# A change to a kernel

A Trainium2 kernel in raw Bass. Each change is traced through the code before it is run; then its result is given, and at the end why.

## The inputs

From the reference program:

~~~python
kernel_name = 'mk_xattn_seq_d2_seqx_r8_3f2e01'
~~~

The reference program's inputs, by name, type and shape:

~~~text
x: float32 [4, 256, 128]
ctx_768: float32 [4, 256, 96]
L0_xattn_Wq1: float32 [128, 1024]
L0_xattn_Wk1: float32 [128, 1024]
L0_xattn_Wv1: float32 [128, 1024]
L0_xattn_Wo1: float32 [1024, 128]
L0_xattn_bo1: float32 [128]
L0_xattn_Wq2: float32 [128, 1024]
L0_xattn_Wk2: float32 [96, 1024]
L0_xattn_Wv2: float32 [96, 1024]
L0_xattn_Wo2: float32 [1024, 128]
L0_xattn_bo2: float32 [128]
L0_xattn_Wp: float32 [128, 1024]
L0_xattn_bp: float32 [1024]
L0_xattn_W2: float32 [512, 128]
L0_xattn_b2: float32 [128]
L0_xattn_g1: float32 [128]
L0_xattn_be1: float32 [128]
L0_xattn_g2: float32 [128]
L0_xattn_be2: float32 [128]
L0_xattn_g3: float32 [128]
L0_xattn_be3: float32 [128]
L1_xattn_ln1_g: float32 [128]
L1_xattn_ln1_b: float32 [128]
L1_xattn_ln2_g: float32 [128]
L1_xattn_ln2_b: float32 [128]
L1_xattn_ln3_g: float32 [128]
L1_xattn_ln3_b: float32 [128]
L1_xattn_q1_w: float32 [128, 128]
L1_xattn_k1_w: float32 [128, 128]
L1_xattn_v1_w: float32 [128, 128]
L1_xattn_o1_w: float32 [128, 128]
L1_xattn_o1_b: float32 [128]
L1_xattn_q2_w: float32 [128, 128]
L1_xattn_k2_w: float32 [128, 96]
L1_xattn_v2_w: float32 [128, 96]
L1_xattn_o2_w: float32 [128, 128]
L1_xattn_o2_b: float32 [128]
L1_xattn_ff1_w: float32 [1024, 128]
L1_xattn_ff1_b: float32 [1024]
L1_xattn_ff2_w: float32 [128, 512]
L1_xattn_ff2_b: float32 [128]
~~~

## The kernel

This version passes the check below. Parts that the changes do not touch are left out, as marked.

~~~python
from contextlib import ExitStack
import numpy as np
import concourse.bass as bass
from concourse import mybir
F32 = mybir.dt.float32
F32R = mybir.dt.float32r
ALU = mybir.AluOpType
ACT = mybir.ActivationFunctionType
AX = mybir.AxisListType
NB, T, D, C, H = 4, 256, 128, 96, 16
DH0, DH1 = 64, 8
NCH = 4
EPS = 1e-5
LEVELS = 255.0
ROUND = 12582912.0
NS, NG, NP, RING = 3, 3, 8, 12
UNITS = 4 * NB
PAIRS = H // 2
L1W = ["q1", "k1", "v1", "o1", "q2", "o2", "k2", "v2"]
FULL = 6
SPLIT = {"q1": 0, "k1": 1, "q2": 2, "k2": 3}
def make_plan():
    plan = []
    def merge(main, side):
        n = max(len(main), 1)
        items = [(8.0 * i / n, 0, i, s) for i, s in enumerate(main)]
        items += [(pos, 1, i, s) for i, (pos, s) in enumerate(side)]
        plan.extend(s for *_, s in sorted(items, key=lambda x: x[:3]))
    def attention_inputs(u, side):
        if u >= UNITS:
            return
        if u < 8:
            for m in range(4):
                side += [(0.45 + 2 * m, ("k", u, m)), (0.95 + 2 * m, ("q", u, m))]
            side += [(2 * (i // 4) + (2.1, 2.7, 3.2, 3.5)[i % 4], ("smax", u, i)) for i in range(12)]
            side.append((5.95, ("mT", u, 0)))
            side += [(4.3, ("v", u, 0)), (6.3, ("v", u, 1))]
        elif u == 8:
            side += [(4.4 + 0.2 * i, ("smax", u, i)) for i in range(8)]
            side.append((6.1, ("mT", u, 0)))
            side.append((2.0, ("v", u, 0)))
        else:
            first, step = {9: (2.4, 0.25), 10: (1.0, 0.38)}.get(u, (0.2, 0.43))
            side += [(first + step * i, ("smax", u, i)) for i in range(16)]
            side.append((max(4.6, first + step * 9), ("mT", u, 0)))
            side.append((7.9, ("mT", u, 1)))
            side.append((1.0, ("v", u, 0)))
    def rest_of_inputs(u, side):
        if u <= 8:
            if u < 8:
                side += [((0.1, 0.7, 1.2, 1.5)[i % 4], ("smax", u, i)) for i in range(12, 16)]
            else:
                side += [(1.0 + 0.15 * (i - 8), ("smax", u, i)) for i in range(8, 16)]
            side.append((1.8 if u < 8 else 2.3, ("mT", u, 1)))
        if u < 8:
            side += [(0.4, ("v", u, 2)), (2.5, ("v", u, 3))]
    plan += [("ln", 0, 0), ("wsplit", 0, 1), ("xh", 0, 0), ("wsplit", 0, 0), ("hT", 0, 0), ("kpad", 0, 0)]
    plan += [("k", 0, 0), ("q", 0, 0), ("k", 0, 1), ("q", 0, 1), ("wsplit", 0, 2), ("ln", 0, 1), ("k", 0, 2), ("q", 0, 2)]
    plan += [("smax", 0, i) for i in range(4)] + [("xh", 0, 1), ("v", 0, 0)]
    plan += [("smax", 0, i) for i in range(4, 8)] + [("mT", 0, 0), ("hT", 0, 1), ("k", 0, 3), ("q", 0, 3), ("v", 0, 1)]
    plan += [("smax", 0, 8), ("smax", 0, 9), ("st", 0, 0), ("smax", 0, 10), ("st", 0, 1), ("smax", 0, 11)]
    for u in range(UNITS + 1):
        main, side = [], []
        if u < UNITS:
            for p in range(PAIRS):
                for jc in range(2):
                    if p + 1 < PAIRS:
                        main.append(("st", u, 2 * p + 2 + jc))
                    elif u + 1 < UNITS:
                        main.append(("st", u + 1, jc))
                if p == 0 and 1 <= u <= 8:
                    main.append(("L", u - 1, PAIRS - 1))
                elif p % 2 == 0 and 1 <= p and u < 8:
                    main.append(("L", u, p - 1))
                if u < 8:
                    main.append(("pv", u, p))
                elif p % 2:
                    main.append(("pv", u, p))
        if u < 2:
            side += [(2.7, ("ln", 0, u + 2)), (3.6, ("xh", 0, u + 2)), (4.7, ("hT", 0, u + 2))]
        rest_of_inputs(u, side)
        if u == 0:
            side += [(0.9, ("csplit", 0, 0)), (2.0, ("load", 1, 0))]
        if u == 1:
            side += [(1.2 + 2.0 * k, ("wsplit", 1, k)) for k in range(3)]
        if u == 2:
            side.append((2.0, ("load", 2, 0)))
        if u == 3:
            side += [(2.7, ("wsplit", 2, 0)), (2.8, ("load", 3, 0)), (6.3, ("qstat", 0, 0))]
        if u == 4:
            side += [(0.1, ("qscal", 0, 0)), (5.4, ("load", 5, 0))]
        if u in (4, 5):
            side += [((0.4, 2.4, 5.7, 7.0)[k], ("qw", 0, 4 * (u - 4) + k)) for k in range(4)]
        if u == 5:
            side.append((7.8, ("qsplit", 0, 0)))
        if u == 7:
            side.append((2.7, ("load", 4, 0)))
        if u == 9:
            side += [(1.0, ("qstat", 1, 0)), (3.0, ("qscal", 1, 0))]
        if u in (10, 11, 12):
            side += [((0.2, 1.4, 5.7, 7.0)[k], ("qw", 1, 4 * (u - 10) + k)) for k in range(4)]
        if u == 13:
            side.append((2.0, ("qsplit", 1, 0)))
        if 6 <= u <= 13:
            side.append((5.4 if u < 8 else 4.2 if u < 10 else 1.3, ("qk", u + 2, 0)))
        if u == 7:
            side += [(3.2, ("stack", 8, 0)), (6.6, ("stack", 8, 1)), (6.7, ("stack", 9, 2))]
        if 8 <= u <= 13:
            side.append((5.0 if u < 10 else 4.1, ("stack", u + 2, 0)))
        if 9 <= u <= 14:
            side.append((0.05, ("stack", u + 1, 1)))
        attention_inputs(u + 1, side)
        c = u - 1
        if 0 <= c < 8:
            side += [(0.7, ("rcp", c, 0)), (1.5, ("rread", c, 0)), (4.5, ("wo", c, 0))]
            k = 1 + c // 4
            side += [(4.9, ("ln", k, c % 4)), (5.6, ("xh", k, c % 4)), (6.5, ("hT", k, c % 4))]
        elif 8 <= c < UNITS:
            side += [(0.8, ("uT", c, 0)), (1.2, ("uT", c, 1)), (1.8, ("oT", c, 0)), (2.4, ("wo", c, 0))]
            k = 2 + c // 4
            at = 3.5 if u == 9 else 2.7
            side += [(at, ("ln", k, c % 4)), (at + 0.8, ("xh", k, c % 4)), (at + 2.0, ("hT", k, c % 4))]
        for layer, first, start in ((0, 6, 0.4), (1, 13, 5.4)):
            b = u - first
            if 0 <= b < NB:
                f = 4 * layer + b
                side += [(start + 0.01 * c4, ("ff1", f, c4)) for c4 in range(NCH)] + [(start + 1.4, ("ff2", f, 0))]
                if layer == 0:
                    at, gap = (2.1, 0.9) if u < 8 else (1.9, 0.7)
                    side += [(at, ("ln", 3, b)), (at + gap, ("xh", 3, b)), (at + 2 * gap, ("hT", 3, b))]
                else:
                    side.append((7.7, ("out", b, 0)))
        merge(main, side)
    return plan
GENERAL = {"q", "k", "smax", "mT", "v", "wo", "hT", "ff1", "ff2", "qk", "uT", "oT"}
def build(nc, x_in, ctx_in, w3_in, wo_in, wp_in, w2_in, l1_in, ff1_in, ff2_in, cols_in, rows_in, out):
    plan = make_plan()
    order, uses, n_of = {}, {}, {}
    in_bank, turn, banks = [0] * (NG + 1), 0, NG
    for s in plan:
        order[s] = n_of.get(s[0], 0)
        n_of[s[0]] = order[s] + 1
        if s[0] in GENERAL:
            k = turn % banks
            turn += 1
            uses[s] = (k, in_bank[k])
            in_bank[k] += 1
        elif s == ("rcp", 2 * NB - 1, 0):
            banks, turn = NG + 1, NG
    ctx = ExitStack()
    with ctx:
        def sb(name, shape, dt=F32, scope=ctx):
            return scope.enter_context(nc.sbuf_tensor(name, shape, dt))
        def sem(name):
            return ctx.enter_context(nc.semaphore(name))
        x = sb("x", [D, 2 * NB, D])
        hh = sb("h_hi", [D, NB, T], F32R)
        hl = sb("h_lo", [D, NB, T], F32R)
        hf = sb("h_full", [D, T])
        chi = sb("ctx_hi", [C, NB * T], F32R)
        clo = sb("ctx_lo", [C, NB * T], F32R)
        Q1, Q2, K1, K2 = (sb(n, [D, H, T], F32R) for n in ("q_hi_lo", "q_hi_max", "k_hi_hi", "k_lo_one"))
        QS, KS = [Q1, Q2], [K1, K2]
        V = sb("v", [D, 2, H * DH0])
        Pr = [sb(f"p{i}", [D, 2 * T]) for i in range(NP)]
        U = sb("u", [D, RING, T])
        R = sb("r", [D, PAIRS, T])
        Rc = sb("r_rows", [D, T])
        Wo = sb("wo", [D, PAIRS, D])
        stage = sb("stage", [D, 3, 1024])
        V1 = [w.rearrange("p (j h r) -> p j h r", j=2, h=H) for w in (stage[:, 2, :], V[:, 0, :])]
# ... lines 172 to 197 left out
        early = ExitStack()
        W3.append([sb("wqkv1_hi", [D, 3, 1024], F32R, early), sb("wqkv1_lo", [D, 3, 1024], F32R, early)])
        early.close()
        F1 = stage[:, 0, :]
        Wf.append([sb("ff1_hi", [D, 1024], F32R), sb("ff1_lo", [D, 1024], F32R)])
        W2[1] = sb("w2_1", [D, NCH, D])
        cf = sb("ctx_full", [C, NB * T])
        on = sb("o_norm", [D, 2, D])
        oT = sb("o_t", [D, T])
        r_dram = [nc.dram_tensor(f"r_scratch{i}", [H, T], F32).ap() for i in range(2)]
        qk_dram = [nc.dram_tensor(f"qk_scratch{i}", [2, 2, DH1, H, T], F32).ap() for i in range(2)]
        pad_dram = nc.dram_tensor("pad_scratch", [2, 1, H, T], F32).ap()
        ps = [ctx.enter_context(nc.psum_tensor(f"bank{i}", [D, 512], F32)) for i in range(8)]
        SB, UB, LB, GB = ps[0:NS], ps[NS], ps[NS + 1], ps[NS + 2:8] + [ps[NS + 1]]
        g_ready = [sem(f"g_ready{i}") for i in range(NG + 1)]
        g_free = [sem(f"g_free{i}") for i in range(NG + 1)]
        hi_done = sem("hi_done")
        st_done = sem("st_done")
# ... lines 216 to 220 left out
        r_put, r_got = sem("r_put"), sem("r_got")
        norm_done = sem("norm_done")
        ln_stats, ln_rstd = sem("ln_stats"), sem("ln_rstd")
        ln_applied, xb_done = sem("ln_applied"), sem("xb_done")
# ... lines 225 to 247 left out
        out_done = sem("out_done")
        hT_steps = [s for s in plan if s[0] == "hT"]
        ff1_steps = [s for s in plan if s[0] == "ff1"]
        def filled(eng, s):
            k, n = uses[s]
            eng.wait_ge(g_ready[k], n + 1)
        def emptied(eng, s):
            k, n = uses[s]
            eng.wait_ge(g_free[k], n + 1)
        def st_four(eng, u, m):
            eng.wait_ge(st_done, 16 * u + 4 * (m + 1))
        def st_half(eng, u, half):
            eng.wait_ge(st_done, 16 * u + 8 * (half + 1))
        def st_through(eng, u):
            eng.wait_ge(st_done, 16 * (u + 1))
        hi_count = {s: 0 for s in plan}
        run = 0
        for s in plan:
            if s[0] in ("q", "k", "hT", "ff1", "qk"):
                run += 2 if s[0] in ("q", "k") else 1
            hi_count[s] = run
        def u_index(u, p):
            return 8 * u + p if u < 8 else 64 + 4 * (u - 8) + p // 2
        def u_end(u):
            return 8 * (u + 1) if u < 8 else 64 + 4 * (u - 7)
        def unit_of(idx):
            return idx // 8 if idx < 64 else 8 + (idx - 64) // 4
        def released(eng, n):
            if n < 128:
                eng.wait_ge(p_used, n // 4 + 1)
            else:
                eng.wait_ge(u_ready, 64 + (n - 128) // 4 + 1)
        def wait_stacked(eng, u, half):
            k = half if ("stack", u, 0) in order else 1
            done = sum(1 for s in plan if s[0] == "stack" and s[1] <= u and (s[1] - u) % 2 == 0 and (s[2] > 0) == k)
            eng.wait_ge(stacked[u % 2][k], 64 * done)
        def kdim(a):
            return D if a % 2 == 0 else C
        def heads(m, odd):
            return slice(4 * m + odd, 4 * m + odd + 3, 2)
        ROWS = [slice(0, 64), slice(64, 128)]
        def view3(ap, n):
            return ap.rearrange("p (a b) -> p a b", a=n)
        def split_weight(eng, s):
            _, a, i = s
            eng.wait_ge(w_hi, order[s] + 1)
            if a < 2:
                r = D if i == 0 else kdim(a)
                hi, lo = (W3[a][k][0:r, i, :] for k in range(2))
                src = stage[0:r, i, :]
            else:
                hi, lo, src = Wf[0][0][:, :], Wf[0][1][:, :], stage[:, 0, :]
            eng.tensor_tensor(lo, src, hi.bitcast(F32), ALU.subtract).then_inc(w_lo[a > 0], 1)
        def split_done(eng, s):
            eng.wait_ge(w_lo[s[1] > 0], order[s] + 1 - 3 * (s[1] > 0))
        block = ctx.enter_context(nc.Block())
        @block.sync
        def _(sp):
            def load_attn(a):
                for k in (1, 0, 2):
                    r = D if k == 0 else kdim(a)
                    sp.dma_start(stage[0:r, k, :], w3_in[a][k]).then_inc(w3_loaded[k], 16)
            sp.dma_start(x[:, 0:2, :], x_in[:, 0:2, :]).then_inc(x_in_sem, 16)
            sp.dma_start(cols[:, :], cols_in).then_inc(cols_loaded, 16)
            load_attn(0)
            sp.dma_start(rows[:, :, :], rows_in.partition_broadcast(D)).then_inc(misc_in, 16)
            sp.dma_start(x[:, 2:8, :], x_in[:, 2:8, :]).then_inc(misc_in, 16)
            sp.dma_start(R[0:C, 0:4, :].rearrange("p a b -> p (a b)"), ctx_in).then_inc(c_in, 16)
            sp.dma_start(Wo[:, :, :], wo_in[0]).then_inc(wo_loaded, 16)
            for s in plan:
                name, u, i = s
                if name == "load":
                    if u == 1:
                        sp.wait_ge(w_lo[0], 3)
                        load_attn(1)
                    elif u == 2:
                        sp.wait_ge(w_lo[1], 3)
                        sp.dma_start(stage[:, 0, :], wp_in).then_inc(loaded[2], 16)
                        sp.dma_start(W2[0][:, :, :], w2_in).then_inc(loaded[2], 16)
                    elif u == 3:
                        filled(sp, ("k", 3, 3))
                        filled(sp, ("v", 3, 3))
                        sp.dma_start(L1[:, 0:FULL, :], l1_in[0]).then_inc(loaded[3], 16)
                        sp.dma_start(L1[0:C, FULL:8, :], l1_in[1]).then_inc(loaded[3], 16)
                    elif u == 5:
                        filled(sp, ("wo", 3, 0))
                        sp.dma_start(Wo[:, :, :], wo_in[1]).then_inc(wo_loaded, 16)
                    elif u == 4:
                        filled(sp, ("k", 7, 3))
                        filled(sp, ("v", 7, 3))
                        sp.wait_ge(w_lo[1], 4)
                        sp.dma_start(F1, ff1_in).then_inc(loaded[4], 16)
                        sp.dma_start(W2[1][:, :, :], ff2_in).then_inc(loaded[4], 16)
                        sp.dma_start(cf[:, :], ctx_in).then_inc(loaded[4], 16)
                elif name == "kpad":
                    sp.wait_ge(k_padded, 1)
                    for one in range(2):
                        for half in range(2):
                            sp.dma_start(pad_dram[one, :, 8 * half:8 * half + 8, :],
                                         K2[65 - one:66 - one, 0:H:2, :].bitcast(F32)).then_inc(pad_put, 16)
                elif name == "rcp":
                    sp.wait_ge(r_done, u + 1)
                    if u >= 2:
                        sp.wait_ge(r_got, 32 * (u - 1))
                    by_head = r_dram[u % 2].rearrange("(k c) i -> c k i", c=4)
                    for c in range(4):
                        sp.dma_start(by_head[c], Rc[32 * c:32 * c + 4, :]).then_inc(r_put, 16)
                elif name == "rread":
                    sp.wait_ge(r_put, 64 * (u + 1))
                    if u >= 1:
                        sp.wait_ge(norm_done, 2 * u)
                    else:
                        sp.wait_ge(c_split, 2)
                    by_side = r_dram[u % 2].rearrange("(p a) i -> a p i", a=2)
                    for a in range(2):
                        sp.dma_start(R[64 * a:64 * a + 64, :, :],
                                     by_side[a].partition_broadcast(64)).then_inc(r_got, 16)
                elif name in ("q", "k") and u < 8:
                    if u >= 1:
                        st_four(sp, u - 1, i)
                    for odd in range(2):
                        sp.wait_ge(hi_done, hi_count[s] - 1 + odd)
                        hs, own, other = heads(i, odd), ROWS[odd], ROWS[1 - odd]
                        if name == "q":
                            sp.dma_start(Q2[own, hs, :].bitcast(F32), Q1[own, hs, :].bitcast(F32)).then_inc(q_copied[i], 16)
                        else:
                            sp.dma_start(K1[other, hs, :].bitcast(F32), K1[own, hs, :].bitcast(F32)).then_inc(k_copied[i], 16)
                elif name == "mT":
                    emptied(sp, s)
                    sp.wait_ge(q_padded, 1)
                    if u >= 1:
                        st_half(sp, u - 1 if u < 8 else max(u - 2, 7), i)
                    dst = Q2 if u < 8 else QS[u % 2]
                    for odd in range(2):
                        row = (64, 0)[odd] if u < 8 else C
                        sp.dma_start(dst[row:row + 1, 8 * i + odd:8 * i + odd + 7:2, :].bitcast(F32),
                                     Mt[i][4 * odd:4 * odd + 4, :].bitcast(F32)).then_inc(m_row[i], 16)
                elif name == "qk":
                    emptied(sp, s)
                    if order[s] >= 2:
                        for half in range(2):
                            wait_stacked(sp, u - 2, half)
                    for w in range(2):
                        for s_, part in enumerate((QKh, QKl)):
                            sp.dma_start(qk_dram[u % 2][w, s_].rearrange("d h i -> h d i"),
                                         part[:, w * T:w * T + T].bitcast(F32)).then_inc(qk_put, 16)
                elif name == "stack":
                    sp.wait_ge(qk_put, 64 * (order[("qk", u, 0)] + 1))
                    if i == 0:
                        st_half(sp, max(u - 2, 7), 0)
                    else:
                        st_through(sp, max(u - 2, 7))
                    hs = (slice(0, 8), slice(8, 16), slice(0, 16))[i]
                    if u in (8, 9):
                        sp.wait_ge(pad_put, 64)
                        sp.dma_start(KS[u % 2][32:C, hs, :].bitcast(F32),
                                     pad_dram[0][:, hs, :].partition_broadcast(C - 32)).then_inc(padded[i], 16)
                        sp.dma_start(KS[u % 2][C:C + 1, hs, :].bitcast(F32), pad_dram[1][:, hs, :]).then_inc(padded[i], 16)
                    for t in range(2):
                        q16, k16 = (w[u % 2][16 * t:16 * t + 16, hs, :].bitcast(F32)
                                    .rearrange("p h i -> p (h i)") for w in (QS, KS))
                        part = qk_dram[u % 2][0, t, :, hs, :].rearrange("d h i -> d (h i)")
                        sp.dma_start(q16, part.unsqueeze(0).to_broadcast([2, DH1, part.shape[1]]))\
                          .then_inc(stacked[u % 2][i > 0], 16)
                        sp.dma_start(k16, qk_dram[u % 2][1, :, :, hs, :].rearrange("s d h i -> s d (h i)"))\
                          .then_inc(stacked[u % 2][i > 0], 16)
                elif name == "out":
                    emptied(sp, ("ff2", 4 + u, 0))
                    sp.dma_start(out[:, 2 * u:2 * u + 2, :], x[:, 2 * u:2 * u + 2, :]).then_inc(out_done, 16)
            sp.wait_ge(out_done, 16 * NB)
        @block.gpsimd
        def _(g):
            chain, zeroes, quantized = [0], [0], [0]
            def link(ins):
                ins.then_inc(pool, 1)
                chain[0] += 1
                g.wait_ge(pool, chain[0])
            link(g.memset(ident[:, :], 0.0))
            link(g.affine_select(out=ident[:, :], in_=ident[:, :], compare_op=ALU.not_equal, fill=1.0,
                                 base=0, pattern=[[-1, D]], channel_multiplier=1))
            link(g.memset(lsel[:, :, :], 1.0))
            link(g.memset(lsel[:, :, 0:4], 0.0))
            for k in range(4):
                link(g.memset(lsel[:, k, k:k + 1], 1.0))
            link(g.memset(qs[:, :, :], -3.0e38))
            g.memset(mhalf[:, :], -0.5).then_inc(consts, 1)
            g.wait_ge(consts, 1)
            def quantize(w, j):
                r, n = w.shape
                sc = lambda k: qs[0:r, k, j:j + 1]
                t = stage[0:r, 1, 0:n]
                link(g.tensor_scalar(t, w, sc(8), ROUND, ALU.mult, ALU.add))
                link(g.tensor_scalar(t, t, -ROUND, sc(3), ALU.add, ALU.max))
                link(g.tensor_scalar(t, t, sc(4), sc(2), ALU.min, ALU.mult))
                link(g.tensor_tensor(t, t, w, ALU.subtract))
                g.tensor_tensor(w, w, t, ALU.add).then_inc(q_quant, 1)
                g.wait_ge(q_quant, quantized[0] + 1)
                quantized[0] += 1
            for s in plan:
                name, u, i = s
                if name == "pv" and u < 8:
                    g.wait_ge(u_ready, u_index(u, i) + 1)
                    first, second = (Pr[order[("st", u, 2 * i + jc)] % NP][:, :] for jc in range(2))
                    g.tensor_tensor(first, first, second, ALU.add).then_inc(p_added, 1)
                    g.wait_ge(p_added, order[s] + 1)
                elif name == "wsplit" and u > 0:
                    split_weight(g, s)
                    split_done(g, s)
                elif name == "rread":
                    g.wait_ge(r_got, 32 * (u + 1))
                    g.wait_ge(u_free, u_end(u))
                    for half in range(2):
                        at = (8 * u + 4 * half) % RING
                        g.tensor_tensor(U[:, at:at + 4, :], U[:, at:at + 4, :],
                                        R[:, 4 * half:4 * half + 4, :], ALU.mult).then_inc(norm_done, 1)
                        g.wait_ge(norm_done, 2 * u + half + 1)
                elif name == "ln":
                    n = order[s]
                    g.wait_ge(ln_stats, n + 1)
                    link(g.tensor_scalar(rs0[:, :], mv[:, :, 1], EPS, None, ALU.add))
                    g.tensor_tensor(rs[:, :], rs0[:, :], mhalf[:, :], ALU.pow).then_inc(ln_rstd, 1)
                    g.wait_ge(ln_rstd, n + 1)
                elif name == "xh":
                    g.wait_ge(ln_applied, order[s] + 1)
                    if order[s] == 0:
                        g.wait_ge(misc_in, 32)
                    for t in range(2):
                        ins = g.tensor_tensor(x[:, 2 * i + t, :], x[:, 2 * i + t, :], rows[:, u, :], ALU.add)
                        if t == 0:
                            link(ins)
                    ins.then_inc(xb_done, 1)
                    g.wait_ge(xb_done, order[s] + 1)
                elif name == "kpad":
                    for odd in range(2):
                        rest, hs = ROWS[1 - odd], slice(odd, H, 2)
                        link(g.memset(K2[rest, hs, :].bitcast(F32), 0.0))
                        g.memset(K2[rest.start:rest.start + 1, hs, :].bitcast(F32), 1.0).then_inc(k_padded, 1)
                        g.wait_ge(k_padded, odd + 1)
                elif name == "qstat":
                    g.wait_ge(q_stats, u + 1)
                    g.partition_all_reduce(qs[:, 1, :], qs[:, 0, :], D, bass.bass_isa.ReduceOp.max).then_inc(q_all, 1)
                    g.wait_ge(q_all, u + 1)
                elif name == "qw":
                    g.wait_ge(q_scal, u + 1)
                    if u == 0:
                        quantize(L1[0:D if i < FULL else C, i, :], i)
                    elif i < 8:
                        quantize(F1[:, D * i:D * i + D], 0)
                    else:
                        quantize(W2[1][:, i - 8, :], 1)
                elif name == "v" and u in (8, 9):
                    if u == 8:
                        g.wait_ge(w_lo[1], 3)
                    else:
                        g.wait_ge(u_ready, u_end(7))
                    w = V1[u % 2]
                    link(g.memset(w[:, :, :, DH1:32], 0.0))
                    g.memset(w[:, :, :, DH1:DH1 + 1], 1.0).then_inc(zeroed, 1)
                    zeroes[0] += 1
                    g.wait_ge(zeroed, zeroes[0])
        @block.scalar
        def _(act):
            for s in plan:
                name, u, i = s
# ... lines 512 to 527 left out
                elif name in ("q", "k"):
# ... lines 529 to 531 left out
                    for odd in range(2):
                        act.activation((Q1 if name == "q" else K1)[ROWS[odd], heads(i, odd), :],
                                       view3(bank[ROWS[odd], :], 2), ACT.Copy).then_inc(hi_done, 1)
                elif name == "mT":
                    filled(act, s)
                    if u >= 1:
# ... lines 538 to 554 left out
                elif name == "st":
                    n = order[s]
                    act.wait_ge(st_done, n + 1)
                    if n >= NP:
                        released(act, n - NP)
                    act.activation(Pr[n % NP][:, :], SB[n % NS][:, :], ACT.Exp,
                                   scale=float(DH0 if u < 8 else DH1) ** -0.5).then_inc(exp_done, 1)
                elif name == "pv":
                    n = u_index(u, i)
                    act.wait_ge(u_ready, n + 1)
                    if n >= RING:
                        w = unit_of(n - RING)
                        filled(act, ("wo", w, 0) if w < 8 else ("uT", w, 1))
                    act.activation(U[:, n % RING, :], UB[:, 0:T], ACT.Copy).then_inc(u_free, 1)
                elif name == "hT":
                    filled(act, s)
                    if order[s] == 0:
# ... lines 572 to 589 left out
                elif name == "oT":
                    filled(act, s)
                    if u > 8:
                        filled(act, ("wo", u - 1, 0))
                    act.activation(oT[:, :], bank[:, 0:T], ACT.Copy).then_inc(free, 1)
        @block.vector
        def _(v):
            chain = [0]
            def link(ins):
                ins.then_inc(dve, 1)
                chain[0] += 1
                v.wait_ge(dve, chain[0])
# ... lines 602 to 604 left out
            for s in plan:
# ... lines 606 to 617 left out
                elif name in ("q", "k"):
# ... lines 619 to 628 left out
                    ins.then_inc(free, 1)
                elif name == "smax":
                    filled(v, s)
                    p, ic = i // 2, i % 2
                    if u >= 2:
                        filled(v, ("mT", u - 2, p // 4))
                    v.tensor_reduce(negm[u % 2][:, ic, p // 4, p % 4:p % 4 + 5:4], view3(bank[:, :], 2), AX.X, ALU.max,
                                    negate=True).then_inc(free, 1)
                elif name == "v":
                    if u < 8 and i % 2 == 1:
# ... lines 639 to 641 left out
                        v.tensor_copy(V[:, i % 2, 512 * (i // 2):512 * (i // 2) + 512], bank[:, :]).then_inc(free, 1)
                elif name == "rcp":
                    v.wait_ge(p_used, 4 * (u + 1))
                    if u >= 1:
                        v.wait_ge(r_put, 64 * u)
                    v.reciprocal(Rc[:, :], LB[:, 0:T]).then_inc(r_done, 1)
                elif name == "wo":
                    filled(v, s)
                    b = u % 4
                    v.wait_ge(xb_done, order[("xh", [0, 1, 3, 4][u // 4], b)] + 1)
                    v.tensor_tensor(x[:, 2 * b:2 * b + 2, :], view3(bank[:, 0:T], 2), x[:, 2 * b:2 * b + 2, :],
                                    ALU.add).then_inc(free, 1)
                elif name == "ff2":
                    filled(v, s)
                    b = u % 4
                    v.wait_ge(xb_done, order[("xh", 2 + 3 * (u // 4), b)] + 1)
                    v.tensor_tensor(x[:, 2 * b:2 * b + 2, :], view3(bank[:, 0:T], 2), x[:, 2 * b:2 * b + 2, :],
                                    ALU.add).then_inc(free, 1)
                elif name == "ln":
                    if u == 0:
                        v.wait_ge(x_in_sem, 16) if i == 0 else v.wait_ge(misc_in, 32)
                    elif u == 3:
                        emptied(v, ("ff2", i, 0))
                    else:
                        emptied(v, ("wo", {1: 0, 2: 4, 4: 8, 5: 12}[u] + i, 0))
                    n = order[s]
                    if n:
# ... lines 669 to 674 left out
                    v.bn_aggr(mv[:, 1, :], bst[:, 1, :]).then_inc(ln_stats, 1)
                elif name == "xh":
                    n = order[s]
                    v.wait_ge(ln_stats, n + 1)
# ... lines 679 to 681 left out
                    for t in range(2):
                        ins = v.tensor_scalar(xhat[:, t, :], x[:, 2 * i + t, :], mv[:, t, 0:1], rs[:, t:t + 1],
                                              ALU.subtract, ALU.mult)
                    ins.then_inc(ln_applied, 1)
                elif name == "hT":
                    v.wait_ge(hi_done, hi_count[s])
                    n = order[s]
# ... lines 689 to 691 left out
                    v.tensor_scalar(dst, bank[:, 0:T], cols[:, 2 * u:2 * u + 1], cols[:, 2 * u + 1:2 * u + 2],
                                    ALU.mult, ALU.add).then_inc(free, 1)
                    emptied(v, s)
                    v.tensor_tensor(hl[:, i, :], dst, hh[:, i, :].bitcast(F32), ALU.subtract).then_inc(h_split, 1)
                elif name == "ff1":
# ... lines 697 to 701 left out
                    v.scalar_tensor_tensor(gT[:, i, :], bank[:, T:2 * T], cols[:, 12 + 8 * layer + i:13 + 8 * layer + i],
                                           gl[:, i % 2, :], ALU.add, ALU.mult).then_inc(free, 1)
                elif name == "qk":
                    v.wait_ge(hi_done, hi_count[s])
# ... lines 706 to 710 left out
                elif name == "uT":
# ... lines 712 to 717 left out
                    v.tensor_tensor(on[:, i, :].rearrange("p (h d) -> p h d", d=DH1), w[:, :, 0:DH1],
                                    rec.unsqueeze(2).to_broadcast([D, H, DH1]), ALU.mult).then_inc(free, 1)
                elif name == "qstat":
                    v.wait_ge(loaded[3 + u], 32 if u == 0 else 48)
# ... lines 722 to 730 left out
                elif name == "qscal":
# ... lines 732 to 735 left out
                    link(v.tensor_tensor(qs[:, 2, 8:16], mx, mn, ALU.add))
                    link(v.tensor_scalar(qs[:, 2, 0:8], qs[:, 2, 8:16], 1.0 / LEVELS, None, ALU.mult))
                    link(v.reciprocal(qs[:, 8, 0:8], qs[:, 2, 0:8]))
                    link(v.tensor_tensor(qs[:, 3, 8:16], mn, qs[:, 8, 0:8], ALU.mult))
                    link(v.tensor_scalar(qs[:, 4, 8:16], qs[:, 3, 8:16], ROUND, None, ALU.add))
                    link(v.tensor_scalar(qs[:, 3, 0:8], qs[:, 4, 8:16], -ROUND, -1.0, ALU.add, ALU.mult))
                    v.tensor_scalar(qs[:, 4, 0:8], qs[:, 3, 0:8], LEVELS, None, ALU.add).then_inc(q_scal, 1)
                elif name == "qsplit":
# ... lines 744 to 755 left out
        def _(pe):
            def claim(s):
                k, n = uses[s]
                if n:
                    pe.wait_ge(g_free[k], n)
                elif k == NG:
                    pe.wait_ge(r_done, 8)
                return GB[k]
            def three(dst, w, m, k, start=True, stop=True):
                pe.matmul(dst, w[0], m[0], start=start, stop=False, skip_group_check=True)
                pe.matmul(dst, w[1], m[0], start=False, stop=False, skip_group_check=True)
                return pe.matmul(dst, w[0], m[1], start=False, stop=stop, skip_group_check=True)
            pe.wait_ge(consts, 1)
            for s in plan:
# ... lines 770 to 773 left out
                if name in ("q", "k"):
# ... lines 775 to 781 left out
                    else:
                        pe.wait_ge(h_split, order[("hT", a, b)] + 1)
                        src = [hh[:, b, :], hl[:, b, :]]
                    rk = C if of_ctx else D
                    for k in range(2):
                        at = D * (2 * i + k)
                        ins = three(bank[:, k * T:k * T + T], [W3[a][z][0:rk, j, at:at + D] for z in range(2)], src, rk)
                    ins.then_inc(ready, 1)
                elif name == "smax":
                    p, ic = i // 2, i % 2
                    if u < 8:
# ... lines 793 to 805 left out
                    ins.then_inc(ready, 1)
                elif name == "mT":
                    emptied(pe, ("smax", u, 8 * i + 7))
                    for ic in range(2):
                        ins = pe.transpose(bank[0:8, ic * D:ic * D + D], negm[u % 2][:, ic, i, :], ident[:, :])
                    ins.then_inc(ready, 1)
                elif name == "v":
                    b = u % 4
                    if u < 8:
                        a, dk, half, jc = u // 4, kdim(u // 4), i // 2, i % 2
                        split_done(pe, ("wsplit", a, 2))
                        at = b * T + jc * D
                        if a == 0:
                            pe.wait_ge(h_split, order[("hT", 0, b)] + 1)
                            keys = [w[:, b, jc * D:jc * D + D] for w in (hh, hl)]
                        else:
                            pe.wait_ge(c_split, 2)
                            keys = [chi[:, at:at + D], clo[:, at:at + D]]
                        w = [W3[a][k][0:dk, 2, 512 * half:512 * half + 512] for k in range(2)]
                        ins = three(bank[:, :], keys, w, dk)
                    else:
                        pe.wait_ge(q_quant, 8)
                        j = L1W.index("v1" if u < 12 else "v2")
                        if u < 12:
                            pe.wait_ge(h_split, order[("hT", 3, b)] + 1)
                        else:
                            pe.wait_ge(loaded[4], 48)
                        for jc in range(2):
                            at = b * T + jc * D
                            keys = hf1[:, b, jc * D:jc * D + D] if u < 12 else cf[:, at:at + D]
                            ins = pe.matmul(bank[:, jc * D:jc * D + D], keys, L1[0:D if u < 12 else C, j, :],
                                            start=True, stop=True)
                    ins.then_inc(ready, 1)
                elif name == "st":
                    n, p, jc = order[s], i // 2, i % 2
                    if n >= NS:
                        pe.wait_ge(exp_done, n - NS + 1)
                    pe.wait_ge(m_row[p // 4], 32 * (u + 1))
                    bank = SB[n % NS]
                    if u < 8:
                        pe.wait_ge(k_padded, 2)
# ... lines 847 to 852 left out
                    else:
                        terms = [(KS[u % 2], QS[u % 2], C + 1)]
                    for j in range(2):
                        h = 2 * p + j
                        for k, (k_of, q_of, rk) in enumerate(terms):
                            ins = pe.matmul(bank[:, j * T:j * T + T], k_of[0:rk, h, jc * D:jc * D + D], q_of[0:rk, h, :],
                                            start=(k == 0), stop=(k == len(terms) - 1))
                    ins.then_inc(st_done, 1)
                elif name == "pv":
                    n = u_index(u, i)
                    bank = UB
                    if n:
                        pe.wait_ge(u_free, n)
                    pe.wait_ge(exp_done, order[("st", u, 2 * i + 1)] + 1)
                    if u < 8:
                        emptied(pe, ("v", u, 2 * (i // 4)))
                        emptied(pe, ("v", u, 2 * (i // 4) + 1))
                        for jc in range(2):
                            pr = Pr[order[("st", u, 2 * i + jc)] % NP]
                            for j in range(2):
                                h = 2 * i + j
                                ins = pe.matmul(bank[64 * j:64 * j + 64, 0:T], V[:, jc, DH0 * h:DH0 * h + DH0],
                                                pr[:, j * T:j * T + T], start=(jc == 0), stop=(jc == 1))
                    else:
                        emptied(pe, ("v", u, 0))
                        pe.wait_ge(zeroed, 1 if u == 8 else 2)
                        for jc in range(2):
                            for c in range(4):
                                h = 4 * (i // 2) + c
                                pr = Pr[order[("st", u, 2 * (h // 2) + jc)] % NP]
                                ins = pe.matmul(bank[32 * c:32 * c + 32, 0:T], V1[u % 2][:, jc, h, :],
                                                pr[:, (h % 2) * T:(h % 2) * T + T], start=(jc == 0), stop=(jc == 1),
                                                tile_position=(0, 32 * c))
                    ins.then_inc(u_ready, 1)
                elif name == "L":
                    k = i // 2
                    if k == 0 and u >= 1:
                        pe.wait_ge(r_done, u)
                    pe.wait_ge(p_added, 8 * u + i + 1)
                    for c in range(4):
                        h = 4 * k + c
                        pr = Pr[order[("st", u, 2 * (h // 2))] % NP]
                        ins = pe.matmul(LB[32 * c:32 * c + 32, 0:T], lsel[:, k, :], pr[:, (h % 2) * T:(h % 2) * T + T],
                                        start=(k == 0), stop=(k == 3), tile_position=(0, 32 * c))
                    ins.then_inc(p_used, 1)
                elif name == "wo":
                    if u < 8:
                        pe.wait_ge(wo_loaded, 16 * (u // 4 + 1))
                        pe.wait_ge(norm_done, 2 * (u + 1))
                        for t in range(2):
                            for p in range(PAIRS):
                                ins = pe.matmul(bank[:, t * D:t * D + D], U[:, (8 * u + p) % RING, t * D:t * D + D],
                                                Wo[:, p, :], start=(p == 0), stop=(p == PAIRS - 1))
                    else:
                        emptied(pe, ("oT", u, 0))
                        j = L1W.index("o1" if u < 12 else "o2")
                        for t in range(2):
                            ins = pe.matmul(bank[:, t * D:t * D + D], oT[:, t * D:t * D + D], L1[:, j, :],
                                            start=True, stop=True)
                    ins.then_inc(ready, 1)
                elif name == "hT":
                    pe.wait_ge(ln_applied, order[s] + 1)
                    for t in range(2):
                        ins = pe.transpose(bank[:, t * D:t * D + D], xhat[:, t, :], ident[:, :])
                    ins.then_inc(ready, 1)
                elif name == "ff1":
                    layer, b = u // 4, u % 4
                    pe.wait_ge(h_split, order[("hT", 2 + 3 * layer, b)] + 1)
                    if layer == 0:
                        split_done(pe, ("wsplit", 2, 0))
                    else:
                        pe.wait_ge(q_split, 2)
                    for half, ch in ((0, NCH + i), (1, i)):
                        ins = three(bank[:, half * T:half * T + T], [w[:, ch * D:ch * D + D] for w in Wf[layer]],
                                    [hh[:, b, :], hl[:, b, :]], D)
                    ins.then_inc(ready, 1)
                elif name == "ff2":
                    layer = u // 4
                    emptied(pe, ("ff1", u, NCH - 1))
                    if layer == 0:
                        pe.wait_ge(loaded[2], 32)
                    else:
                        pe.wait_ge(q_quant, 20)
                    for t in range(2):
                        for c in range(NCH):
                            ins = pe.matmul(bank[:, t * D:t * D + D], gT[:, c, t * D:t * D + D], W2[layer][:, c, :],
                                            start=(c == 0), stop=(c == NCH - 1))
                    ins.then_inc(ready, 1)
                elif name == "qk":
                    b, cross = u % 4, u >= 12
                    pe.wait_ge(q_split, 1)
                    pe.wait_ge(h_split, order[("hT", 4 if cross else 3, b)] + 1)
                    for half, nm in ((0, "q2" if cross else "q1"), (1, "k2" if cross else "k1")):
                        r = C if nm == "k2" else D
                        k = SPLIT[nm]
                        src = [chi[:, b * T:b * T + T], clo[:, b * T:b * T + T]] if nm == "k2" else [hh[:, b, :], hl[:, b, :]]
                        ins = three(bank[:, half * T:half * T + T], [L1hi[0:r, k, :], L1lo[0:r, k, :]], src, r)
                    ins.then_inc(ready, 1)
                elif name == "uT":
                    pe.wait_ge(u_free, u_end(u))
                    for g4 in range(4):
                        at = (64 + 4 * (u - 8) + g4) % RING
                        ins = pe.transpose(bank[:, g4 * D:g4 * D + D], U[:, at, i * D:i * D + D], ident[:, :])
                    ins.then_inc(ready, 1)
                elif name == "oT":
# ... lines 958 to 962 left out
def kernel(**inputs):
# ... lines 964 to 986 left out
    t = {n: nc.dram_tensor("in_" + n, w.shape, F32, kind="ExternalInput").ap() for n, w in arrays.items()}
    out = nc.dram_tensor("out", (D, 2 * NB, D), F32, kind="ExternalOutput").ap()
# ... lines 989 to 995 left out
~~~

## The check

Each version is built for the chip and then run in the instruction-level simulator with its race detector on. The run must end, and the outputs must be finite and agree with the reference within bounds. A version can fail by a data race, a semaphore race, a deadlock, NaN or inf, wrong values, a read of memory that it has not written, or a refusal by the build. The simulator fills memory that was never written with NaN and refuses most reads of bytes that still belong to an earlier tile.

## Change 1, to the kernel above

~~~diff
--- before.py
+++ after.py
@@ -13,7 +13,7 @@
 EPS = 1e-5
 LEVELS = 255.0
 ROUND = 12582912.0
-NS, NG, NP, RING = 3, 3, 8, 12
+NS, NG, NP, RING = 3, 3, 8, 13
 UNITS = 4 * NB
 PAIRS = H // 2
 L1W = ["q1", "k1", "v1", "o1", "q2", "o2", "k2", "v2"]
@@ -48,10 +48,10 @@
     def rest_of_inputs(u, side):
         if u <= 8:
             if u < 8:
-                side += [((0.1, 0.7, 1.2, 1.5)[i % 4], ("smax", u, i)) for i in range(12, 16)]
+                side += [((0.1, 0.5, 0.8, 1.2)[i % 4], ("smax", u, i)) for i in range(12, 16)]
             else:
                 side += [(1.0 + 0.15 * (i - 8), ("smax", u, i)) for i in range(8, 16)]
-            side.append((1.8 if u < 8 else 2.3, ("mT", u, 1)))
+            side.append((1.7 if u < 8 else 2.3, ("mT", u, 1)))
         if u < 8:
             side += [(0.4, ("v", u, 2)), (2.5, ("v", u, 3))]
     plan += [("ln", 0, 0), ("wsplit", 0, 1), ("xh", 0, 0), ("wsplit", 0, 0), ("hT", 0, 0), ("kpad", 0, 0)]
@@ -112,9 +112,10 @@
         attention_inputs(u + 1, side)
         c = u - 1
         if 0 <= c < 8:
-            side += [(0.7, ("rcp", c, 0)), (1.5, ("rread", c, 0)), (4.5, ("wo", c, 0))]
+            side += [(1.25, ("rcp", c, 0)), (1.8, ("rread", c, 0)), (4.9, ("wo", c, 0))]
+            side += [((2.95, 3.1, 3.9, 4.1)[j], ("norm", c, j)) for j in range(4)]
             k = 1 + c // 4
-            side += [(4.9, ("ln", k, c % 4)), (5.6, ("xh", k, c % 4)), (6.5, ("hT", k, c % 4))]
+            side += [(5.5, ("ln", k, c % 4)), (6.3, ("xh", k, c % 4)), (7.1, ("hT", k, c % 4))]
         elif 8 <= c < UNITS:
             side += [(0.8, ("uT", c, 0)), (1.2, ("uT", c, 1)), (1.8, ("oT", c, 0)), (2.4, ("wo", c, 0))]
             k = 2 + c // 4
@@ -355,7 +356,7 @@
                 elif name == "rread":
                     sp.wait_ge(r_put, 64 * (u + 1))
                     if u >= 1:
-                        sp.wait_ge(norm_done, 2 * u)
+                        sp.wait_ge(norm_done, 8 * u)
                     else:
                         sp.wait_ge(c_split, 2)
                     by_side = r_dram[u % 2].rearrange("(p a) i -> a p i", a=2)
@@ -453,14 +454,13 @@
                 elif name == "wsplit" and u > 0:
                     split_weight(g, s)
                     split_done(g, s)
-                elif name == "rread":
+                elif name == "norm":
                     g.wait_ge(r_got, 32 * (u + 1))
                     g.wait_ge(u_free, u_end(u))
-                    for half in range(2):
-                        at = (8 * u + 4 * half) % RING
-                        g.tensor_tensor(U[:, at:at + 4, :], U[:, at:at + 4, :],
-                                        R[:, 4 * half:4 * half + 4, :], ALU.mult).then_inc(norm_done, 1)
-                        g.wait_ge(norm_done, 2 * u + half + 1)
+                    for p in (2 * i, 2 * i + 1):
+                        at = (8 * u + p) % RING
+                        g.tensor_tensor(U[:, at, :], U[:, at, :], R[:, p, :], ALU.mult).then_inc(norm_done, 1)
+                        g.wait_ge(norm_done, 8 * u + p + 1)
                 elif name == "ln":
                     n = order[s]
                     g.wait_ge(ln_stats, n + 1)
@@ -898,7 +898,7 @@
                 elif name == "wo":
                     if u < 8:
                         pe.wait_ge(wo_loaded, 16 * (u // 4 + 1))
-                        pe.wait_ge(norm_done, 2 * (u + 1))
+                        pe.wait_ge(norm_done, 8 * (u + 1))
                         for t in range(2):
                             for p in range(PAIRS):
                                 ins = pe.matmul(bank[:, t * D:t * D + D], U[:, (8 * u + p) % RING, t * D:t * D + D],
~~~

### Trace

1. The diff, in order.
 - `RING` goes from 12 to 13. This touches `U` (`[D, RING, T]`), every `% RING` index, and ACT's `n >= RING` and `unit_of(n - RING)`.
 - In `rest_of_inputs`, `smax` 12..15 move to 0.1, 0.5, 0.8, 1.2, and `mT` half 1 moves to 1.7 for u < 8.
 - For c < 8, `rcp` moves 0.7→1.25, `rread` 1.5→1.8 and `wo` 4.5→4.9. Four `norm` steps are new at 2.95, 3.1, 3.9, 4.1. `ln`, `xh`, `hT` move to 5.5, 6.3, 7.1.
 - SP's `rread` waits on `norm_done` at 8u.
 - GpSimd's multiply runs under `norm`, one slot per instruction, eight increments a unit.
 - PE's `wo` waits on `norm_done` at 8(u+1).

2. Does the larger `U` fit? It grows by T·4 = 1024 bytes per partition. Lines 172 to 197 hold further allocations and the `early` stack, so the total cannot be formed. The growth is one slot. This stays a small open risk.

3. Slot arithmetic. For unit u < 8 the copies write slots (8u+p)%13.
 - Unit 0 uses 0..7.
 - Unit 1 uses 8,9,10,11,12,0,1,2.
 - Unit 7 has n=56..63: 4..11.
 The old code took four-slot slices, and `at:at+4` at RING 13 would have crossed the end (unit 1 would start at 8, then at 12). The new code computes `at = (8 * u + p) % RING` for each p, so no slice wraps. PE's `wo` uses `(8 * u + p) % RING` and `uT` uses `(64 + 4 * (u - 8) + g4) % RING`, also one slot at a time. Writer and readers agree.

4. Can ACT overwrite a slot before its readers finish? ACT waits `filled(act, ("wo", w, 0) if w < 8 else ("uT", w, 1))` with w = `unit_of(n - 13)`.
 - n=8..12 write fresh slots without a wait.
 - n=13 (unit 1, p=5) reuses slot 0 and waits for `wo` of unit 0. That `wo` itself waited for `norm_done` 8, so both the GpSimd writes and the PE reads are behind it.
 - n=60 (unit 7, p=4) has 47, unit 5. n=61 has 48, unit 6.
 - n=69 has 56, unit 7. n=76 has 63, unit 7. n=77 has 64, unit 8, so `uT` (8,1). PE completes matmuls in order, so `uT` (8,0) is finished too.
 Every reuse is covered.

5. Could that wait deadlock? Not through this wait, if `wo`(u-1) stands in the plan before `pv`(u,5). For 1 ≤ u ≤ 7 the main list has 16 st + 4 L + 8 pv = 28 entries.
 - `pv` indices are 3,6,10,13,17,20,24,27, so `pv` 4 is at 4.857 and `pv` 5 at 5.714.
 - `wo` is at 4.9, now after `pv` 4. At RING 12, p=4 would have needed `wo`(u-1), but at 13 n=8u+4 gives 8u-9, unit u-2.
 - The first needing entry is p=5 at 5.714 > 4.9.
 The two changes depend on each other, and they match. In unit 8 n=64..67 look back to 51..54, unit 6.

6. The denominator chain. `L`(u-1,7) is index 2, at 0.57, and in unit 8 (16+1+4 = 21 entries) at 0.76. `rcp` at 1.25 follows it, and DVE waits `p_used` 4(u+1). The next writer of `LB` is `L`(u,1), index 9, at 2.57. It waits `r_done` u, and `rcp`(u-1) is at 1.25. No cycle appears, and no PE write overlaps the DVE read.

7. Bank rotation switches at `("rcp", 7, 0)`, now at 1.25 in unit 8. Steps after it get k = 3 first, which is `LB`. `claim` has `elif k == NG: pe.wait_ge(r_done, 8)` for n=0. `rcp` 7 needs `p_used` 32 from `L`(7,7) at 0.76, and `smax`(8,8) and (8,9) at 1.0 and 1.15, whose PE parts are earlier. `uses` is derived from the same plan on all engines, so the counts stay consistent.

8. `R` and `r_got`. Normalisation of unit c waits `r_got` 32(c+1), all the increments issued so far, so both DMAs have landed. The Trainium skill's DMA page warns that only the full count means landed data. Could the next two DMAs fill the count or overwrite `R`? SP issues them after `norm_done` 8(c+1), the last multiply of unit c. For u=0 the wait on `c_split` 2 stays, protecting the context held in `R`. `r_put` and `Rc` keep their waits: DVE waits 64u before rewriting `Rc`.

9. `norm_done` counts. Step (u,i) covers p=2i and 2i+1, waiting 8u+p+1 after each. i=0 in unit 0 gives 1,2; i=3 gives 7,8; unit 7 ends at 64. `wo` waits 8(u+1), `rread` 8u. No printed waiter keeps the factor 2. One engine increments in order, with a wait after each. `u_free` at `u_end(u)` orders ACT's copies before the first multiply. `norm` operands are SBUF only, legal for GpSimd, and each core reads its own partitions.

10. Moving the multiply out of `rread` on GpSimd takes along both waits, and both are kept in `norm`. What did other GpSimd steps inherit from them? `pv` adds have their own `u_ready`, `ln` its `ln_stats`, `xh` its `ln_applied`, and `qw` its `q_scal`; none touches `U` or `R`. The last `norm` is at 4.1, before `wo` at 4.9.

11. Later `wo`. `load` 5 in unit 4 is at 5.4 with `filled(sp, ("wo", 3, 0))`; `wo`(3) at 4.9 still precedes it. `Wo` is replaced only after PE has read it, and `wo`(4) waits `wo_loaded` 32. `ln` at 5.5 waits `emptied` of `wo`, earlier in the plan.

12. Later `ln`/`xh`/`hT`. In unit 1 the chain of `hT`(0,3) ends at 4.7, before `ln`(1,0) at 5.5. In units 6 and 7 layer-3 steps end at 3.9, in 8 at 3.3; each chain ends before the next begins, as the shared `mv`, `xhat` and `hf` want. Consumers: `q`(4,0) is in unit 3, `hT`(1,0) in unit 1; `q`(7) is in unit 6, `hT`(1,3) in unit 4. `ff1`(0) is at 0.4 of unit 6, `hT`(2,0) at 7.1 of unit 5. `ff1`(3) is in unit 9, `hT`(2,3) in unit 8. All in order. The guards on rewriting `hh` are partly left out, but the readers only get further ahead of the write.

13. Earlier `smax` and `mT`. `q`/`k`(u,3) are at 6.95 and 6.45 of unit u-1, before `smax` 12 at 0.1. `mT` half 1 at 1.7 follows `smax` 15 at 1.2, and `emptied(pe, ("smax", u, 8 * i + 7))` stays. SP's `st_half` needs st (u-1,15), in unit u-1. `st`(u,8) at 3.14 waits `m_row[1]`. No printed wait points forward in the plan.

14. Weighing. No printed line leads to a fault. The riskiest new access is ACT's write to slot 0 at n=13 while unit 0's values are still being scaled and read; `filled(act, ("wo", w, 0) ...)`, with `wo` behind `norm_done` 8, closes it, and 4.9 < 5.714 keeps it free of a cycle. Left over are the unseen SBUF total and any unprinted use of `norm_done` or `U`. The forecast is a pass.

Verdict before the run: it passes the check (chance of passing: 87 in 100).

### Result

The version passed the check.

## Why change 1 passed

A near version deadlocked:

~~~text
DeadlockException: Deadlock detected!
simulate(): machine quiescent with 9 timeline(s) still parked — deadlock:
  Core 0: ACT waits for PE, PE waits for ACT.
  Core 0: ACT is stuck at I-1856 (Activation, kernel.py:568): g_ready1 (Sem101) is 26 and must be >= 27. PE I-6232 (Matmult, kernel.py:904) would add 1, but comes 16 instructions after I-6216, where PE is stuck; 123 more instructions would add to it.
  Core 0: PE is stuck at I-6216 (EventSemaphore, just before kernel.py:904): g_free1 (Sem105) is 25 and must be >= 26. ACT I-1992 (Activation, kernel.py:539) would add 1, but comes 93 instructions after I-1856, where ACT is stuck; 124 more instructions would add to it.
[cut]
~~~

From that version to this one (the hunks that bear on the fault; 4 others are left out):

~~~diff
--- before.py
+++ after.py
@@ -14,5 +14,5 @@
 LEVELS = 255.0
 ROUND = 12582912.0
-NS, NG, NP, RING = 3, 3, 8, 12
+NS, NG, NP, RING = 3, 3, 8, 13
 UNITS = 4 * NB
 PAIRS = H // 2
@@ -113,8 +113,8 @@
         c = u - 1
         if 0 <= c < 8:
-            side += [(1.85, ("rcp", c, 0)), (2.6, ("rread", c, 0)), (5.5, ("wo", c, 0))]
-            side += [((3.9, 4.1, 4.9, 5.1)[j], ("norm", c, j)) for j in range(4)]
+            side += [(1.25, ("rcp", c, 0)), (1.8, ("rread", c, 0)), (4.9, ("wo", c, 0))]
+            side += [((2.95, 3.1, 3.9, 4.1)[j], ("norm", c, j)) for j in range(4)]
             k = 1 + c // 4
-            side += [(6.1, ("ln", k, c % 4)), (6.7, ("xh", k, c % 4)), (7.5, ("hT", k, c % 4))]
+            side += [(5.5, ("ln", k, c % 4)), (6.3, ("xh", k, c % 4)), (7.1, ("hT", k, c % 4))]
         elif 8 <= c < UNITS:
             side += [(0.8, ("uT", c, 0)), (1.2, ("uT", c, 1)), (1.8, ("oT", c, 0)), (2.4, ("wo", c, 0))]
~~~

The tightest place is the reuse of a slot in `U`. ACT's copy for `pv` waits `filled(act, ("wo", w, 0) if w < 8 else ("uT", w, 1))` with w = `unit_of(n - RING)`, and ACT works in plan order. So the awaited `wo` must not depend on anything that ACT does after that copy.

The near version had `RING` 12 and `wo` at 5.5. In a unit of 28 main entries `pv` 4 is entry 17, at 4.857. There n = 8u+4 looks back to 8u-8, unit u-1, whose `wo` comes later. The message shows that cycle: ACT, in a `pv` copy, needs `g_ready1` at 27 from the `wo` matmul I-6232. PE is parked before that `wo` until `g_free1` reaches 26, behind I-1856 on ACT. The message gives ACT's I-1992 (kernel.py:539), 93 instructions after I-1856, as the instruction that would add to `g_free1`; by the plan, in unit 1, the bank's previous user is `q`(2,2) at 4.95, whose ACT copy also comes after `pv` 4.

With `RING` 13, `pv` 4 looks back to 8u-9, unit u-2. The first copy that needs unit u-1 is `pv` 5, entry 20, at 5.714, and `wo` now stands at 4.9. The deciding rule comes from the code's wait and plan order; the message confirms its breach. `RING` 12 with `wo` at 4.9 would still put `wo` after `pv` 4 (not run).

On a chip. No chip run of this version is shown, and a pass in the simulator leaves that open.

The trace in hindsight. The forecast was right. Step 5 decided it: 8u+4-13 = 8u-9 belongs to unit u-2, and 4.9 lies before `pv` 5 at 8·20/28 = 5.714. Recounted, the 28 entries, the 4.857 for `pv` 4 and the look-backs of step 4 (47, 48, 56, 63, 64) all hold, as do the slots of step 3. The pass settles step 2's doubt about the space for one more slot, and shows in the simulator that no unprinted use of `norm_done` or `U` breaks. Step 12 rested partly on left-out guards for `hh`, which it said. Only the simulator has run this version.

To carry over. When plan positions or a ring's size change in such a kernel, compute for each slot reuse which unit's reader is awaited. Then check that this reader stands before the waiting copy in the plan that the engines follow.
